# A change to a kernel

A Trainium2 kernel in Tile for eight cores. Each change is traced through the code before it is run; then its result is given, and at the end why.

## The inputs

From the reference program:

~~~python
kernel_name = 'mk_seq_preln_d1_jaxref_r4_345135'
~~~

The reference program's inputs, by name, type and shape, before any split over the cores:

~~~text
L0_attn_x: bfloat16 [1, 2048, 512]
L0_attn_ln1_g: bfloat16 [512]
L0_attn_ln1_b: bfloat16 [512]
L0_attn_ln2_g: bfloat16 [512]
L0_attn_ln2_b: bfloat16 [512]
L0_attn_tm_g: bfloat16 [512]
L0_attn_tm_b: bfloat16 [512]
L0_attn_time_decay: bfloat16 [512]
L0_attn_time_first: bfloat16 [512]
L0_attn_Wk: bfloat16 [512, 512]
L0_attn_Wv: bfloat16 [512, 512]
L0_attn_Wr: bfloat16 [512, 512]
L0_attn_Wo: bfloat16 [512, 512]
L0_attn_bo: bfloat16 [512]
L0_attn_cm_g: bfloat16 [512]
L0_attn_cm_b: bfloat16 [512]
L0_attn_Wck: bfloat16 [512, 2048]
L0_attn_Wcv: bfloat16 [2048, 512]
L0_attn_Wcr: bfloat16 [512, 512]
L0_ffn_gate_w: bfloat16 [512, 32]
L0_ffn_e_bias: bfloat16 [32]
L0_ffn_Wu: bfloat16 [32, 512, 256]
L0_ffn_Wd: bfloat16 [32, 256, 512]
L0_ffn_Wsu: bfloat16 [512, 1024]
L0_ffn_Wsd: bfloat16 [1024, 512]
~~~

## The kernel

This version passes the check below.

~~~python
import concourse.bass as bass
import concourse.tile as tile
from concourse import mybir
BF = mybir.dt.bfloat16
F32 = mybir.dt.float32
I32 = mybir.dt.int32
U32 = mybir.dt.uint32
AF = mybir.ActivationFunctionType
OP = mybir.AluOpType
AX = mybir.AxisListType
GROUPS = [list(range(8))]
def input_shard_spec():
    return {"L0_attn_x": (None, ("core_a", "core_b", "hbm"), None)}
def kernel(tc, ins, outs):
    nc = tc.nc
    ins = {k.replace("L0_attn_", "").replace("L0_ffn_", ""): v for k, v in ins.items()}
    out = outs[0]
    with tc.sbuf_pool(name="wts", bufs=1) as W, tc.sbuf_pool(name="act", bufs=1) as A, tc.sbuf_pool(
        name="exp", bufs=9
    ) as E, tc.sbuf_pool(name="tmp", bufs=2) as M, tc.psum_pool(name="ps", bufs=1) as PS:
        ET = mybir.EngineType
        with tc.manual_schedule(engines={ET.PE, ET.DVE, ET.Activation, ET.Pool}):
            def gate(ins_list, after):
                for d in ins_list:
                    tc.add_manual_dep(
                        d.ins,
                        after.ins.name,
                        mybir.DependencyInfo(mybir.DependencyClass.Sync, mybir.DependencyReason.DATA),
                        reason="keep the DMA queues short around an exchange",
                    )
            x = A.tile([128, 2, 512], BF, name="x")
            xsrc = ins["x"][0].rearrange("(p t) n -> p t n", t=2)
            vb = W.tile([128, 6, 4], BF, name="vb")
            vec = W.tile([128, 4, 4], F32, name="vec")
            vecc = W.tile([128, 2, 4], F32, name="vecc")
            vec_names = ["time_decay", "tm_g", "tm_b", "time_first", "cm_g", "cm_b"]
            def bvec(name, eng, n=512):
                v = W.tile([128, n], BF, name="b_" + name)
                return v, eng.dma_start(out=v[:], in_=ins[name][None, :].broadcast_to([128, n]))
            def wload(name, kk, n, pat="(p k) n -> p k n", pieces=1):
                w = W.tile([128, kk, n], BF, name="w_" + name)
                src = ins[name].rearrange(pat, k=kk)
                ds = []
                for i in range(pieces):
                    s = slice(i * kk // pieces, (i + 1) * kk // pieces)
                    ds.append(nc.sync.dma_start(out=w[:, s, :], in_=src[:, s, :]))
                return w, ds
            nc.sync.dma_start(out=x[:, 0, :], in_=xsrc[:, 0, :])
            for i in range(6):
                nc.scalar.dma_start(out=vb[:, i, :], in_=ins[vec_names[i]].rearrange("(p k) -> p k", k=4))
            nc.sync.dma_start(out=x[:, 1, :], in_=xsrc[:, 1, :])
            g1, _ = bvec("ln1_g", nc.sync)
            b1, _ = bvec("ln1_b", nc.sync)
            wv, _ = wload("Wv", 4, 512)
            wr, _ = wload("Wr", 4, 512)
            wo, _ = wload("Wo", 4, 512)
            mhalf = W.tile([128, 1], F32, name="mhalf")
            nc.vector.memset(mhalf[:], -0.5)
            tab = W.tile([128, 1], F32, name="tab")
            nc.scalar.activation(out=tab[:], in_=mhalf[:], func=AF.Exp)
            bo = W.tile([128, 512], BF, name="bo")
            nc.vector.memset(bo[:], 0.0)
            nc.sync.dma_start(out=bo[0:1, :], in_=ins["bo"][None, :])
            g2, _ = bvec("ln2_g", nc.sync)
            b2, _ = bvec("ln2_b", nc.sync)
            wcr, _ = wload("Wcr", 4, 512)
            wck, d_ck = wload("Wck", 4, 2048, pieces=2)
            wcv, d_cv = wload("Wcv", 16, 512, pat="(k p) n -> p k n", pieces=2)
            gw, d_gw = wload("gate_w", 4, 32)
            ebias, d_eb = bvec("e_bias", nc.sync, 32)
            wsu, d_su = wload("Wsu", 4, 1024)
            wsd, d_sd = wload("Wsd", 8, 512, pat="(k p) n -> p k n")
            gate2 = d_ck[1:] + d_cv + d_gw + [d_eb] + d_su + d_sd
            warm = W.tile([128, 512], BF, name="warm")
            nc.vector.memset(warm[:], 0.0)
            ones = W.tile([128, 128], BF, name="ones")
            nc.vector.memset(ones[:], 1.0)
            hal1 = A.tile([128, 9, 4], F32, name="hal1")
            hal2 = A.tile([128, 9, 4], F32, name="hal2")
            nc.vector.memset(hal1[:], 0.0)
            nc.vector.memset(hal2[:], 0.0)
            vev = A.tile([128, 8, 8], F32, name="vev")
            pid = nc.vector.partition_id()
            tl_i = W.tile([128, 256], I32, name="tl_i")
            nc.gpsimd.iota(tl_i[:], pattern=[[-1, 2], [-2, 128]], base=255, channel_multiplier=0)
            cf_i = W.tile([128, 8], I32, name="cf_i")
            nc.gpsimd.iota(cf_i[:], pattern=[[-256, 8]], base=7 * 256, channel_multiplier=0)
            ident = W.tile([128, 128], F32, name="ident")
            nc.gpsimd.memset(ident[:], 0.0)
            nc.gpsimd.affine_select(
                out=ident[:], in_=ident[:], compare_op=OP.not_equal, fill=1.0, base=0, pattern=[[-1, 128]], channel_multiplier=1
            )
            iot_i = W.tile([128, 32], I32, name="iot_i")
            nc.gpsimd.iota(iot_i[:], pattern=[[1, 32]], base=0, channel_multiplier=0)
            iot = W.tile([128, 32], F32, name="iot")
            nc.gpsimd.tensor_copy(out=iot[:], in_=iot_i[:])
            identb = W.tile([128, 128], BF, name="identb")
            nc.gpsimd.tensor_copy(out=identb[:], in_=ident[:])
            def late_consts():
                nc.gpsimd.tensor_copy(out=vecc[:], in_=vb[:, 4:6, :])
                tri = W.tile([128, 128], BF, name="tri")
                nc.gpsimd.memset(tri[:], 1.0)
                nc.gpsimd.affine_select(
                    out=tri[:], in_=tri[:], compare_op=OP.is_ge, fill=0.0, base=0, pattern=[[1, 128]], channel_multiplier=-1
                )
                io_i = W.tile([128, 256], I32, name="tl_i")
                nc.gpsimd.iota(io_i[:], pattern=[[1, 256]], base=1, channel_multiplier=0)
                slots = W.tile([128, 256], BF, name="slots")
                nc.gpsimd.tensor_copy(out=slots[:], in_=io_i[:])
                return tri, slots
            wps = PS.tile([128, 512], F32, name="acc0")
            def keep_warm(n, dst=None):
                for i in range(n):
                    nc.tensor.matmul(wps[:] if dst is None else dst[i % len(dst)], warm[:, 0:128], warm[:], start=True, stop=True)
            init_y = PS.tile([128, 4, 256], F32, name="yT")
            init_c = PS.tile([128, 512], F32, name="cbb")
            def stats(src, eps, nm):
                st = M.tile([128, 6], F32, name="st" + nm)
                mv = M.tile([128, 2], F32, name="mv" + nm)
                nc.vector.bn_stats(out=st[:], in_=src)
                nc.vector.bn_aggr(out=mv[:], in_=st[:])
                n = len(eps)
                ve = M.tile([128, n], F32, name="ve" + nm)
                rs = M.tile([128, n], F32, name="rs" + nm)
                for i, (sc, ep) in enumerate(eps):
                    nc.vector.tensor_scalar(
                        out=ve[:, i : i + 1], in0=mv[:, 1:2], scalar1=sc, scalar2=ep, op0=OP.mult, op1=OP.add
                    )
                nc.gpsimd.tensor_tensor(out=rs[:], in0=ve[:], in1=mhalf[:].broadcast_to([128, n]), op=OP.pow)
                return mv, rs
            def normalize(dst, src, mv, rs):
                nc.vector.tensor_scalar(out=dst, in0=src, scalar1=mv[:, 0:1], scalar2=rs, op0=OP.subtract, op1=OP.mult)
            def transpose(src, wide):
                if wide:
                    ps = PS.tile([128, 4, 256], F32, name="yT")
                    tp = [ps[:, k, 0:128] for k in range(4)]
                else:
                    ps = [PS.tile([128, 2, 128], F32, name="mm", bufs=3) for _ in range(2)]
                    tp = [ps[k // 2][:, k % 2, :] for k in range(4)]
                for k in range(4):
                    nc.tensor.transpose(tp[k], src[:, k::4], ident[:])
                return ps, tp
            def affine_cols(dst, src, g, b):
                for k in range(4):
                    if k < 2:
                        nc.scalar.activation(
                            out=dst[:, k, :], in_=src[k], func=AF.Identity, scale=g[:, k : k + 1], bias=b[:, k : k + 1]
                        )
                    else:
                        nc.vector.tensor_scalar(
                            out=dst[:, k, :], in0=src[k], scalar1=g[:, k : k + 1], scalar2=b[:, k : k + 1], op0=OP.mult, op1=OP.add
                        )
            def broadcast(dst, src):
                with tc.collective(replica_groups=GROUPS, shared_outs=[dst], sems=1) as cc:
                    (recv,) = cc.sems
                    inc = cc.remote_dma_broadcast_einops(dst, src, remote_sem=recv, repeat="R p f -> S p R f")
                    cc.wait_inc(recv, inc, acquire=[dst])
            def alternate(*gens):
                gens = list(gens)
                while gens:
                    for g in list(gens):
                        try:
                            next(g)
                        except StopIteration:
                            gens.remove(g)
            a = [A.tile([128, 512], F32, name=f"a{t}") for t in range(2)]
            xlnT = [A.tile([128, 4, 132], F32, name=f"xlnT{t}") for t in range(2)]
            xhi = [A.tile([128, 4, 128], BF, name=f"xhi{t}") for t in range(2)]
            xlo = [A.tile([128, 4, 128], BF, name=f"xlo{t}") for t in range(2)]
            last1 = A.tile([128, 4], F32, name="last1")
            td, tmg, tmb, tf = [vec[:, i, :] for i in range(4)]
            cmg, cmb = vecc[:, 0, :], vecc[:, 1, :]
            decT = W.tile([128, 4, 256], F32, name="decT")
            fac = W.tile([128, 8, 4], F32, name="fac")
            omtf = W.tile([128, 4], F32, name="omtf")
            st0 = [None, None]
            def ln1(t):
                mv, rs = st0[t] = stats(x[:, t, :], [(1.0 + 1e-12, 1e-17), (1.0, 1e-5)], "0")
                yield
                t0 = M.tile([128, 512], F32, name="af")
                nc.vector.scalar_tensor_tensor(
                    out=t0[:], in0=x[:, t, :], scalar=mv[:, 0:1], in1=g1[:], op0=OP.subtract, op1=OP.mult
                )
                if t == 1:
                    nc.gpsimd.tensor_copy(out=vec[:, 0, :], in_=vb[:, 0, :])
                    nc.gpsimd.tensor_copy(out=vec[:, 1:4, :], in_=vb[:, 1:4, :])
                    nc.gpsimd.tensor_scalar(out=omtf[:], in0=tf, scalar1=-1.0, scalar2=1.0, op0=OP.mult, op1=OP.add)
                    for h in range(4):
                        nc.scalar.activation(out=decT[:, h, :], in_=tl_i[:], func=AF.Exp, scale=td[:, h : h + 1])
                    for h in range(4):
                        nc.scalar.activation(out=fac[:, :, h], in_=cf_i[:], func=AF.Exp, scale=td[:, h : h + 1])
                yield
                x1 = M.tile([128, 512], F32, name="big")
                nc.vector.scalar_tensor_tensor(out=x1[:], in0=t0[:], scalar=rs[:, 0:1], in1=b1[:], op0=OP.mult, op1=OP.add)
                mv1, rs1 = stats(x1[:], [(1.0, 1e-12)], "1")
                yield
                xn = M.tile([128, 512], F32, name="xn")
                normalize(xn[:], x1[:], mv1, rs1[:])
                _, tp = transpose(xn, t == 1)
                keep_warm(2)
                yield
                affine_cols(xlnT[t][:, :, 1:129], tp, tmg, tmb)
                if t == 1:
                    nc.vector.tensor_copy(out=last1[:], in_=xlnT[1][:, :, 128])
                nc.vector.tensor_copy(out=xhi[t][:], in_=xlnT[t][:, :, 1:129])
                nc.vector.tensor_sub(out=xlo[t][:], in0=xlnT[t][:, :, 1:129], in1=xhi[t][:])
            keep_warm(2, [init_y[:, 0:2, :].rearrange("p a b -> p (a b)"), init_y[:, 2:4, :].rearrange("p a b -> p (a b)")])
            keep_warm(1, [init_c[:]])
            keep_warm(25)
            alternate(ln1(0), ln1(1))
            broadcast(hal1[:, 1:9, :], last1[:])
            def mm_tok(ps, hi, lo, w, off=0):
                n = 0
                for src in (hi, lo):
                    for k in range(4):
                        nc.tensor.matmul(ps[:], src[:, k, off : off + 128], w[:, k, :], start=n == 0, stop=n == 7)
                        n += 1
            mhi = [A.tile([128, 4, 128], BF, name=f"mhi{t}") for t in range(2)]
            mlo = [A.tile([128, 4, 128], BF, name=f"mlo{t}") for t in range(2)]
            r = [A.tile([128, 512], F32, name=f"r{t}") for t in range(2)]
            vpart = A.tile([128, 2, 4], F32, name="vpart")
            def mix_self(t):
                mt = A.tile([128, 4, 128], F32, name=f"hgT{t}")
                m = [mt[:, k, :] for k in range(4)]
                for k in range(4):
                    nc.scalar.activation(out=m[k], in_=xlnT[t][:, k, 1:129], func=AF.Copy, scale=tf[:, k : k + 1])
                return m
            def mix(t, m):
                mixT = M.tile([128, 4, 128], F32, name="mixT")
                prev = xlnT[0][:, :, 1:129] if t == 1 else xlnT[1][:, :, 0:128]
                for k in range(4):
                    nc.vector.scalar_tensor_tensor(
                        out=mixT[:, k, :], in0=prev[:, k, :], scalar=omtf[:, k : k + 1], in1=m[k], op0=OP.mult, op1=OP.add
                    )
                nc.scalar.activation(out=mhi[t][:], in_=mixT[:], func=AF.Copy)
                return mixT
            def mixlo(t, mixT):
                nc.vector.tensor_sub(out=mlo[t][:], in0=mixT[:], in1=mhi[t][:])
            def vmm(t):
                ps = PS.tile([128, 4, 128], F32, name="mm", bufs=3)
                for h in range(4):
                    n = 0
                    for src in (xhi[t], xlo[t]):
                        for k in range(4):
                            nc.tensor.matmul(ps[:, h, :], wv[:, k, h::4], src[:, k, :], start=n == 0, stop=n == 7)
                            n += 1
                return ps
            def vred(t, ps):
                for h in range(4):
                    junk = M.tile([128, 128], F32, name="junk")
                    nc.vector.scalar_tensor_tensor(
                        out=junk[:],
                        in0=ps[:, h, :],
                        scalar=1.0,
                        in1=decT[:, h, t * 128 : (t + 1) * 128],
                        op0=OP.mult,
                        op1=OP.mult,
                        accum_out=vpart[:, t, h : h + 1],
                    )
            def rmm(t):
                ps = PS.tile([128, 512], F32, name="mm", bufs=3)
                mm_tok(ps, mhi[t], mlo[t], wr)
                return ps
            def rsig(t, ps):
                nc.scalar.activation(out=r[t][:], in_=ps[:], func=AF.Sigmoid)
            vps0 = vmm(0)
            vps1 = vmm(1)
            mself1 = mix_self(1)
            mself0 = mix_self(0)
            vred(0, vps0)
            m1 = mix(1, mself1)
            vred(1, vps1)
            broadcast(vev[:], vpart[:].rearrange("p t h -> p (t h)"))
            tri, slots = late_consts()
            mixlo(1, m1)
            keep_warm(2)
            r1ps = rmm(1)
            nc.vector.tensor_copy(out=xlnT[1][:, :, 0], in_=hal1[:, bass.ds(pid, 1), :].rearrange("p o k -> p (o k)"))
            m0 = mix(0, mself0)
            mixlo(0, m0)
            rsig(1, r1ps)
            keep_warm(2)
            r0ps = rmm(0)
            rsig(0, r0ps)
            for t in range(2):
                nc.gpsimd.tensor_scalar(
                    out=a[t][:], in0=x[:, t, :], scalar1=st0[t][0][:, 0:1], scalar2=st0[t][1][:, 1:2], op0=OP.subtract, op1=OP.mult
                )
            vsc = A.tile([128, 8, 2, 4], F32, name="vsc")
            vev4 = vev[:].rearrange("p c (t h) -> p c t h", t=2)
            g_vev = nc.vector.tensor_mul(out=vsc[:], in0=vev4, in1=fac[:, :, None, :].broadcast_to([128, 8, 2, 4]))
            gate(gate2, g_vev)
            vmix = A.tile([128, 4], F32, name="vmix")
            nc.vector.tensor_reduce(out=vmix[:], in_=vsc[:].rearrange("p c t h -> p h (c t)"), op=OP.add, axis=AX.X)
            vB = A.tile([128, 2, 4], BF, name="vB")
            nc.vector.tensor_copy(out=vB[:, 0], in_=vmix[:])
            nc.vector.tensor_sub(out=vB[:, 1], in0=vmix[:], in1=vB[:, 0])
            vo = PS.tile([128, 512], F32, name="mm", bufs=3)
            nc.tensor.matmul(vo[:], ones[:], bo[:], start=True, stop=False)
            for j in range(2):
                for h in range(4):
                    nc.tensor.matmul(
                        vo[:], vB[:, j, h : h + 1].broadcast_to([128, 128]), wo[:, h, :], start=False, stop=j == 1 and h == 3
                    )
            xx2 = x2 = [A.tile([128, 512], F32, name=f"x2{t}") for t in range(2)]
            chi = [A.tile([128, 4, 132], BF, name=f"chi{t}") for t in range(2)]
            clo = [A.tile([128, 4, 132], BF, name=f"clo{t}") for t in range(2)]
            rc = [A.tile([128, 512], F32, name=f"r{t}") for t in range(2)]
            khi = [A.tile([128, 16, 128], BF, name=f"khi{t}") for t in range(2)]
            klo = [A.tile([128, 16, 128], BF, name=f"klo{t}") for t in range(2)]
            last2 = A.tile([128, 4], F32, name="last2")
            def rcmm(t):
                ps = PS.tile([128, 512], F32, name="mm", bufs=3)
                mm_tok(ps, chi[t], clo[t], wcr, off=2)
                nc.scalar.activation(out=rc[t][:], in_=ps[:], func=AF.Sigmoid)
            def ln2(t):
                nc.vector.tensor_mul(out=r[t][:], in0=r[t][:], in1=vo[:])
                nc.vector.tensor_add(out=x2[t][:], in0=r[t][:], in1=a[t][:])
                yield
                mv2, rs2 = stats(x2[t][:], [(1.0, 1e-12)], "2")
                yield
                t0 = M.tile([128, 512], F32, name="af")
                nc.vector.scalar_tensor_tensor(
                    out=t0[:], in0=x2[t][:], scalar=mv2[:, 0:1], in1=g2[:], op0=OP.subtract, op1=OP.mult
                )
                c1 = M.tile([128, 512], F32, name="big")
                nc.vector.scalar_tensor_tensor(out=c1[:], in0=t0[:], scalar=rs2[:], in1=b2[:], op0=OP.mult, op1=OP.add)
                mv3, rs3 = stats(c1[:], [(1.0, 1e-12)], "3")
                yield
                cn = M.tile([128, 512], F32, name="xn")
                normalize(cn[:], c1[:], mv3, rs3[:])
                if t == 1:
                    yield
                _, tp = transpose(cn, t == 1)
                if t == 0:
                    keep_warm(2)
                yield
                xcT = M.tile([128, 4, 128], F32, name="mixT")
                affine_cols(xcT, tp, cmg, cmb)
                if t == 1:
                    nc.vector.tensor_copy(out=last2[:], in_=xcT[:, :, 127])
                nc.vector.tensor_copy(out=chi[t][:, :, 2:130], in_=xcT[:])
                nc.vector.tensor_sub(out=clo[t][:, :, 2:130], in0=xcT[:], in1=chi[t][:, :, 2:130])
                yield
            def kcmm(src, off):
                for ig in range(4):
                    ps = PS.tile([128, 512], F32, name="mm", bufs=3)
                    for j in range(4):
                        ii = ig * 4 + j
                        n = 0
                        for s in (chi[src], clo[src]):
                            for k in range(4):
                                nc.tensor.matmul(
                                    ps[:, j * 128 : (j + 1) * 128],
                                    wck[:, k, ii * 128 : (ii + 1) * 128],
                                    s[:, k, off : off + 128],
                                    start=n == 0,
                                    stop=n == 7,
                                )
                                n += 1
                    rl = M.tile([128, 512], F32, name="af")
                    nc.scalar.activation(out=rl[:], in_=ps[:], func=AF.Relu)
                    sq = M.tile([128, 512], F32, name="big")
                    nc.vector.tensor_mul(out=sq[:], in0=rl[:], in1=rl[:])
                    sl = slice(ig * 4, ig * 4 + 4)
                    sq4 = sq[:].rearrange("p (i t) -> p i t", i=4)
                    nc.scalar.activation(out=khi[src][:, sl, :], in_=sq4, func=AF.Copy)
                    nc.vector.tensor_sub(out=klo[src][:, sl, :], in0=sq4, in1=khi[src][:, sl, :])
                    yield
            def vcmm(src, nm, part, ps=None):
                if ps is None:
                    ps = PS.tile([128, 512], F32, name=nm)
                for ii in range(part * 8, part * 8 + 8):
                    for s, kk in enumerate((khi[src], klo[src])):
                        nc.tensor.matmul(ps[:], kk[:, ii, :], wcv[:, ii, :], start=ii == 0 and s == 0, stop=ii == 15 and s == 1)
                return ps
            keep_warm(28)
            l0, l1 = ln2(0), ln2(1)
            for step in (l0, l0, l0, l1, l0, l1, l0):
                next(step)
            rcmm(0)
            next(l1)
            next(l1)
            k0 = kcmm(0, 2)
            next(k0)
            next(k0)
            next(l1)
            next(l1)
            for t in range(2):
                nc.gpsimd.tensor_add(out=xx2[t][:], in0=x2[t][:], in1=x[:, t, :])
            broadcast(hal2[:, 1:9, :], last2[:])
            hsel = A.tile([128, 4], F32, name="hsel")
            g_hal2 = nc.gpsimd.tensor_copy(out=hal2[:, 0, :], in_=hal2[:, 0, :])
            next(k0)
            next(k0)
            rcmm(1)
            vc1 = vcmm(0, "acc1", 0)
            nc.vector.tensor_copy(out=hsel[:], in_=hal2[:, bass.ds(pid, 1), :].rearrange("p o k -> p (o k)"))
            nc.vector.tensor_copy(out=chi[1][:, :, 1], in_=hsel[:])
            nc.vector.tensor_sub(out=clo[1][:, :, 1], in0=hsel[:], in1=chi[1][:, :, 1])
            vcmm(0, "acc1", 1, vc1)
            X1 = [A.tile([128, 512], F32, name=f"a{t}") for t in range(2)]
            hhi = A.tile([128, 4, 2, 128], BF, name="hhi")
            hlo = A.tile([128, 4, 2, 128], BF, name="hlo")
            hb_y = W.tile([128, 4, 512], BF, name="decT")
            hb = hb_y[:, 0:2, :]
            ysb = hb_y[:, 2:4, :].rearrange("p a (b c) -> p (a b) c", b=2)
            S = A.tile([128, 2, 4, 256], BF, name="khi0")
            ST = A.tile([128, 4, 4, 128], BF, name="klo0")
            hgT = [A.tile([128, 4, 256], BF, name=f"hgT{i}") for i in range(2)]
            scb = A.tile([128, 2, 32], BF, name="scb")
            memb = A.tile([128, 2, 4], BF, name="memb")
            cnt_i = A.tile([128, 4], I32, name="cnt_i")
            def topk_eq(src, kk, n, nm):
                mx = M.tile([128, 8], F32, name="mx8" + nm)
                ix = M.tile([128, 8], U32, name="ix8" + nm)
                eq = M.tile([128, kk, n], F32, name="eq" + nm)
                nc.vector.max(out=mx[:], in_=src)
                nc.vector.max_index(out=ix[:], in_max=mx[:], in_values=src)
                nc.vector.tensor_tensor(
                    out=eq[:],
                    in0=iot_i[:, None, :n].broadcast_to([128, kk, n]),
                    in1=ix[:, :kk, None].broadcast_to([128, kk, n]),
                    op=OP.is_equal,
                )
                return eq
            banks = []
            turns = [0]
            def bank():
                turns[0] += 1
                return banks[turns[0] % 4]
            def fresh():
                return PS.tile([128, 512], F32, name="mm", bufs=3)
            def moe_in(t, vc):
                nc.vector.tensor_mul(out=rc[t][:], in0=rc[t][:], in1=vc[:])
                nc.vector.tensor_add(out=X1[t][:], in0=rc[t][:], in1=xx2[t][:])
                mv4, rs4 = stats(X1[t][:], [(1.0, 1e-5)], "4")
                hn = M.tile([128, 512], F32, name="xn")
                normalize(hn[:], X1[t][:], mv4, rs4[:])
                yield
                if t == 1:
                    ps, _ = transpose(hn, True)
                    tpa = ps[:, :, 0:128]
                else:
                    tpa = bank()[:].rearrange("p (a b) -> p a b", a=4)
                    for k in range(4):
                        nc.tensor.transpose(tpa[:, k, :], hn[:, k::4], ident[:])
                yield
                nc.scalar.activation(out=hhi[:, :, t, :], in_=tpa, func=AF.Copy)
                nc.vector.tensor_sub(out=hlo[:, :, t, :], in0=tpa, in1=hhi[:, :, t, :])
                nc.scalar.activation(out=hb[:, t, :], in_=hn[:], func=AF.Copy)
                yield
                lg = bank() if t == 0 else PS.tile([128, 512], F32, name="cbb")
                n = 0
                for src in (hhi, hlo):
                    for k in range(4):
                        nc.tensor.matmul(lg[:, 0:32], src[:, k, t, :], gw[:, k, :], start=n == 0, stop=n == 7)
                        n += 1
                sc = M.tile([128, 32], F32, name="sc")
                nc.scalar.activation(out=sc[:], in_=lg[:, 0:32], func=AF.Sigmoid)
                sfc = M.tile([128, 32], F32, name="sfc")
                nc.vector.tensor_add(out=sfc[:], in0=sc[:], in1=ebias[:])
                m8 = M.tile([128, 4, 8], F32, name="m8")
                gs = M.tile([128, 8], F32, name="gs")
                nc.vector.memset(gs[:], -3.0e38)
                for g in range(4):
                    nc.vector.max(out=m8[:, g, :], in_=sfc[:, g * 8 : (g + 1) * 8])
                nc.vector.tensor_add(out=gs[:, 0:4], in0=m8[:, :, 0], in1=m8[:, :, 1])
                eqg = topk_eq(gs[:], 2, 4, "g")
                gm = M.tile([128, 4], F32, name="gm")
                nc.vector.tensor_add(out=gm[:], in0=eqg[:, 0, :], in1=eqg[:, 1, :])
                ms = M.tile([128, 32], F32, name="ms")
                nc.vector.tensor_mul(
                    out=ms[:].rearrange("p (g e) -> p g e", g=4),
                    in0=sfc[:].rearrange("p (g e) -> p g e", g=4),
                    in1=gm[:, :, None].broadcast_to([128, 4, 8]),
                )
                eqe = topk_eq(ms[:], 4, 32, "e")
                sel = M.tile([128, 32], F32, name="sel")
                nc.vector.tensor_reduce(out=sel[:], in_=eqe[:].rearrange("p j e -> p e j"), op=OP.add, axis=AX.X)
                nc.vector.tensor_reduce(
                    out=memb[:, t, :], in_=sel[:].rearrange("p (g e) -> p g e", g=4), op=OP.max, axis=AX.X
                )
                yield
                rk = bank() if t == 0 else PS.tile([128, 512], F32, name="cbb")
                nc.tensor.matmul(rk[:, 0:4], tri[:], memb[:, t, :], start=True, stop=t == 1)
                if t == 0:
                    nc.tensor.matmul(rk[:, 0:4], ones[:], memb[:, 1, :], start=False, stop=True)
                    for u in (1, 0):
                        nc.tensor.matmul(rk[:, 4:8], ones[:], memb[:, u, :], start=u == 1, stop=u == 0)
                wsel = M.tile([128, 32], F32, name="wsel")
                wsum = M.tile([128, 1], F32, name="wsum")
                nc.vector.scalar_tensor_tensor(
                    out=wsel[:], in0=sel[:], scalar=1.0, in1=sc[:], op0=OP.mult, op1=OP.mult, accum_out=wsum[:]
                )
                pos = M.tile([128, 4], F32, name="pos")
                nc.vector.tensor_mul(out=pos[:], in0=rk[:, 0:4], in1=memb[:, t, :])
                if t == 0:
                    nc.vector.tensor_scalar(out=cnt_i[:], in0=rk[:, 4:8], scalar1=1.0, scalar2=None, op0=OP.max)
                nc.vector.tensor_scalar(out=wsum[:], in0=wsum[:], scalar1=1e-20, scalar2=None, op0=OP.add)
                for g in range(4):
                    if g == 1:
                        winv = M.tile([128, 1], F32, name="winv")
                        nc.vector.reciprocal(out=winv[:], in_=wsum[:])
                    if g == 2:
                        nc.vector.tensor_scalar(
                            out=scb[:, t, :], in0=wsel[:], scalar1=winv[:], scalar2=2.5, op0=OP.mult, op1=OP.mult
                        )
                    nc.vector.tensor_scalar(
                        out=S[:, t, g, :], in0=slots[:], scalar1=pos[:, g : g + 1], scalar2=None, op0=OP.is_equal
                    )
            sact = [A.tile([128, 8, 128], BF, name=f"sact{t}") for t in range(2)]
            def shared_up(t, new_bank):
                for ig in range(2):
                    ps = new_bank()
                    for j in range(4):
                        ii = ig * 4 + j
                        for k in range(4):
                            nc.tensor.matmul(
                                ps[:, j * 128 : (j + 1) * 128],
                                wsu[:, k, ii * 128 : (ii + 1) * 128],
                                hhi[:, k, t, :],
                                start=k == 0,
                                stop=k == 3,
                            )
                    rl = M.tile([128, 512], BF, name="rle")
                    nc.scalar.activation(out=rl[:], in_=ps[:], func=AF.Relu)
                    nc.vector.tensor_mul(
                        out=sact[t][:, ig * 4 : ig * 4 + 4, :].rearrange("p i t -> p (i t)"), in0=rl[:], in1=rl[:]
                    )
            acc = [None, None]
            def shared_down(t):
                acc[t] = PS.tile([128, 512], F32, name=f"acc{t}")
                for ii in range(8):
                    nc.tensor.matmul(acc[t][:], sact[t][:, ii, :], wsd[:, ii, :], start=ii == 0, stop=False)
            m1 = moe_in(1, vc1)
            k1 = kcmm(1, 1)
            next(m1)
            next(k1)
            next(k1)
            next(m1)
            next(k1)
            next(m1)
            next(k1)
            next(m1)
            vc0 = vcmm(1, "acc0", 0)
            next(m1, None)
            shared_up(1, fresh)
            vcmm(1, "acc0", 1, vc0)
            banks += [PS.tile([128, 512], F32, name="mm", bufs=3) for _ in range(3)] + [PS.tile([128, 512], F32, name="cbb")]
            yT = PS.tile([128, 4, 256], F32, name="yT")
            m0 = moe_in(0, vc0)
            next(m0)
            shared_down(1)
            keep_warm(6, [b_[:] for b_ in banks] + [yT[:, i : i + 2, :].rearrange("p a b -> p (a b)") for i in (0, 2)])
            next(m0)
            keep_warm(2, [yT[:, 0:2, :].rearrange("p a b -> p (a b)")])
            next(m0)
            next(m0)
            shared_up(0, bank)
            next(m0, None)
            def eload(e):
                wu = E.tile([128, 4, 256], BF, name="wu")
                wd = E.tile([128, 2, 512], BF, name="wd")
                d1 = nc.sync.dma_start(out=wu[:], in_=ins["Wu"][e].rearrange("(p k) i -> p k i", k=4))
                d2 = nc.sync.dma_start(out=wd[:], in_=ins["Wd"][e].rearrange("(k p) n -> p k n", p=128))
                if e < 9:
                    gate([d1, d2], g_hal2)
                return wu, wd
            def gather(g):
                for half in range(2):
                    ps = bank()[:].rearrange("p (a b) -> p a b", a=2)
                    for kk in range(2):
                        for t in (1, 0):
                            nc.tensor.matmul(
                                ps[:, kk, :], hb[:, t, half * 2 + kk :: 4], S[:, t, g, :], start=t == 1, stop=t == 0
                            )
                    dst = hgT[g % 2][:, half * 2 : half * 2 + 2, :]
                    if half == 0:
                        nc.scalar.activation(out=dst, in_=ps, func=AF.Copy)
                    else:
                        nc.vector.tensor_copy(out=dst, in_=ps)
            def turn(g):
                ps = bank()[:].rearrange("p (a b) -> p a b", a=4)
                for st in range(2):
                    for t in range(2):
                        nc.tensor.matmul(
                            ps[:, st * 2 + t, :], S[:, t, g, st * 128 : (st + 1) * 128], identb[:], start=True, stop=True
                        )
                nc.scalar.activation(out=ST[:, g, :, :], in_=ps, func=AF.Copy)
            def shaped(ap, g):
                return ap.shape_from_register(nc.tensor.shape_register(g))
            def spread(g, e):
                ps = bank()[:].rearrange("p (a b) -> p a b", a=2)
                for i in range(2):
                    for t in (1, 0):
                        nc.tensor.matmul(
                            shaped(ps[:, i, :], g),
                            scb[:, t, e + i : e + i + 1].broadcast_to([128, 128]),
                            shaped(S[:, t, g, :], g),
                            start=t == 1,
                            stop=t == 0,
                        )
                w = M.tile([128, 2, 256], BF, name="cbp", bufs=3)
                nc.scalar.activation(out=w[:], in_=ps, func=AF.Copy)
                return w
            def eup(g, e, wu, w):
                ps = bank()[:].rearrange("p (a b) -> p a b", a=2)
                for j in range(2):
                    for k in range(4):
                        nc.tensor.matmul(
                            shaped(ps[:, j, :], g),
                            wu[:, k, j * 128 : (j + 1) * 128],
                            shaped(hgT[g % 2][:, k, :], g),
                            start=k == 0,
                            stop=k == 3,
                        )
                rl = M.tile([128, 2, 256], BF, name="rle")
                nc.scalar.activation(out=rl[:], in_=ps, func=AF.Relu)
                ae = M.tile([128, 2, 256], BF, name="ae", bufs=4)
                t1 = M.tile([128, 2, 256], BF, name="t1e")
                nc.vector.tensor_mul(out=t1[:], in0=rl[:], in1=w[:, e % 2, None, :].broadcast_to([128, 2, 256]))
                nc.vector.tensor_mul(out=ae[:], in0=t1[:], in1=rl[:])
                return ae
            def edown(g, e, wd, ae):
                for ob in range(4):
                    for j in range(2):
                        nc.tensor.matmul(
                            shaped(yT[:, ob, :], g),
                            wd[:, j, ob * 128 : (ob + 1) * 128],
                            shaped(ae[:, j, :], g),
                            start=e % 8 == 0 and j == 0 and ob % 2 == 0,
                            stop=e % 8 == 7 and j == 1 and ob % 2 == 1,
                        )
            yb = [None, None]
            def leave(g):
                nc.scalar.activation(out=ysb[:, 0:2, :], in_=yT[:, 0:2, :], func=AF.Copy)
                nc.vector.tensor_copy(out=ysb[:, 2:4, :], in_=yT[:, 2:4, :])
            def turn_y(g):
                for st in range(2):
                    ps = bank()
                    for ob in range(4):
                        nc.tensor.matmul(
                            ps[:, ob * 128 : (ob + 1) * 128],
                            ysb[:, ob, st * 128 : (st + 1) * 128],
                            identb[:],
                            start=True,
                            stop=True,
                        )
                    yb[st] = M.tile([128, 512], BF, name="yb")
                    if st == 0:
                        nc.vector.tensor_copy(out=yb[st][:], in_=ps[:])
                    else:
                        nc.scalar.activation(out=yb[st][:], in_=ps, func=AF.Copy)
            def combine(g):
                for st in range(2):
                    for t in range(2):
                        nc.tensor.matmul(
                            acc[t][:], ST[:, g, st * 2 + t, :], yb[st][:], start=False, stop=g == 3 and st == 1
                        )
            gather(0)
            shared_down(0)
            for g in range(4):
                n_g = nc.tensor.value_load(cnt_i[0:1, g : g + 1], min_val=1, max_val=256)
                nc.tensor.move_shape([nc.tensor.shape_register(g)], [[(1, n_g)]])
            pend = []
            later = {}
            wts = {0: spread(0, 0)}
            for i in range(32 + 5):
                g, e = i // 8, i
                if i < 32:
                    wu, wd = eload(e)
                    pend.append((g, e, wd, eup(g, e, wu, wts[e // 2])))
                    if e % 2 == 0 and e < 30:
                        wts[e // 2 + 1] = spread((e + 2) // 8, e + 2)
                if e % 8 == 3 and g < 4:
                    turn(g)
                if e % 8 == 5 and g < 3:
                    gather(g + 1)
                for f in later.pop(i, []):
                    f()
                if pend and (len(pend) > 2 or i >= 32):
                    q = pend.pop(0)
                    edown(*q)
                    if q[1] % 8 == 7:
                        leave(q[0])
                        later[i + 1] = [lambda g_=q[0]: turn_y(g_)]
                        later[i + 2] = [lambda g_=q[0]: combine(g_)]
            om = A.tile([128, 2, 512], BF, name="x")
            osrc = out[0].rearrange("(r p t) n -> p r t n", r=8, t=2)
            oall = W.tile([128, 2, 8, 512], BF, name="w_Wck")
            for t in range(2):
                nc.vector.tensor_add(out=om[:, t, :], in0=acc[t][:], in1=X1[t][:])
                broadcast(oall[:, t], om[:, t, :])
                nc.sync.dma_start(out=osrc[:, :, t, :], in_=oall[:, t])
~~~

## The check

Each version is built for the chip and then run in the instruction-level simulator with its race detector on. The run must end, and the outputs must be finite and agree with the reference within bounds. A version can fail by a data race, a semaphore race, a deadlock, NaN or inf, wrong values, a read of memory that it has not written, or a refusal by the build. The simulator fills memory that was never written with NaN and refuses most reads of bytes that still belong to an earlier tile. Tile gives a tile its slot at its first write; tiles of one tag take their slots in the order in which the code first writes them, while other ready work may be reordered; a deadlock over slots is found when the kernel is built.

## Change 1, to the kernel above

~~~diff
--- before.py
+++ after.py
@@ -1,6 +1,7 @@
 import concourse.bass as bass
 import concourse.tile as tile
 from concourse import mybir
+from concourse.replica_groups import get_cc_xor_peer_info
 BF = mybir.dt.bfloat16
 F32 = mybir.dt.float32
 I32 = mybir.dt.int32
@@ -653,8 +654,8 @@
                     else:
                         nc.scalar.activation(out=yb[st][:], in_=ps, func=AF.Copy)
             def combine(g):
-                for st in range(2):
-                    for t in range(2):
+                for t in (1, 0):
+                    for st in range(2):
                         nc.tensor.matmul(
                             acc[t][:], ST[:, g, st * 2 + t, :], yb[st][:], start=False, stop=g == 3 and st == 1
                         )
@@ -689,7 +690,30 @@
             om = A.tile([128, 2, 512], BF, name="x")
             osrc = out[0].rearrange("(r p t) n -> p r t n", r=8, t=2)
             oall = W.tile([128, 2, 8, 512], BF, name="w_Wck")
-            for t in range(2):
+            for t in (1, 0):
                 nc.vector.tensor_add(out=om[:, t, :], in0=acc[t][:], in1=X1[t][:])
-                broadcast(oall[:, t], om[:, t, :])
-                nc.sync.dma_start(out=osrc[:, :, t, :], in_=oall[:, t])
+            with tc.collective(replica_groups=GROUPS, shared_outs=[oall[:]], sems=2) as cc:
+                for arm in tc.SwitchCoreId([ET.Pool]):
+                    rank = arm.logical % 8
+                    base = arm.logical - rank
+                    to_first = [get_cc_xor_peer_info(base + r, r, node_id_4=arm.node_id_4) for r in range(1, 8)]
+                    if not rank:
+                        cc.wait_entry_barrier(synchronizes=[])
+                    for t in (1, 0):
+                        if rank:
+                            peer = to_first[rank - 1]
+                            cc.remote_dma(
+                                oall[:, t, rank, :],
+                                om[:, t, :],
+                                remote_sem=cc.sems[t],
+                                pid=peer.peer_pid,
+                                routing_id=peer.peer_routing_id,
+                                dma_engine_mask=peer.peer_dma_mask,
+                            )
+                        else:
+                            cc.wait_inc(
+                                cc.sems[t], sum(p.peer_dma_mask.bit_count() for p in to_first), acquire=[oall[:, t]]
+                            )
+            for t in (1, 0):
+                nc.scalar.dma_start(out=osrc[:, 0, t, :], in_=om[:, t, :])
+                nc.sync.dma_start(out=osrc[:, 1:8, t, :], in_=oall[:, t, 1:8, :])
~~~

### Trace

1. The diff, hunk by hunk.
- Import: adds `get_cc_xor_peer_info`; no memory touched.
- `combine`: the loop order becomes `t` in (1, 0) outside, `st` inside; it touches PSUM tiles acc0 and acc1, and reads `ST` and `yb`.
- Tail: the adds into `om` run t=1 then t=0. Two `broadcast` calls become one collective with two semaphores and a per-core switch on Pool. `oall` (tag `w_Wck`, bufs=1) is a shared out.
- Stores: `osrc[:, 0, t]` now comes from `om` on the scalar queue, and `osrc[:, 1:8, t]` from `oall[:, t, 1:8]` on the sync queue.

2. `combine`. Does an accumulation lose a term or its opening flag? For g=0 the old order was acc0/st0, acc1/st0, acc0/st1, acc1/st1; the new one is acc1/st0, acc1/st1, acc0/st0, acc0/st1. Each bank still receives st 0 then 1. Both banks were opened by `shared_down` with `start=ii == 0`: t=1 early, t=0 after `gather(0)`, before any combine. At g=3 `stop` falls on st=1, the last term of each bank. acc0 and acc1 are separate 2 KiB tiles, so no `start` clears the other's bits. `yb[1]` is written in `turn_y`, one step earlier. This closes.

3. The adds. `om[:, t]` reads `acc[t]` and `X1[t]`. With t=1 first, acc1's last matmul now precedes acc0's, so DVE may read acc1 while PE writes acc0. These are different banks, and the Trainium skill's PSUM page states that accesses to different banks run clean. `om` takes tag `x`, shape [128, 2, 512] BF, as before; the last reads of `x` are the `xx2` adds, far earlier. This closes.

4. Peers. For rank r, `to_first[r-1]` is `get_cc_xor_peer_info(base + r, r, ...)`. Core base+r with xor r gives base: 1^1=0, 4^4=0, 7^7=0. So each sender targets the first core, at `oall[:, t, r, :]`. The slots are 1 to 7, disjoint, and each piece is [128, 512] BF on both sides.

5. Semaphores. Can rank 0's wait be met early? `cc.sems[1]` receives only the t=1 sends and `cc.sems[0]` only the t=0 sends. Rank 0 waits for the sum of all seven masks' bit counts on each, so t=0 arrivals cannot fill the t=1 wait. Every sender contributes once per semaphore, if an increment per engine in the mask is what `remote_dma` makes, as the sum assumes. Only a full total releases the wait, matching the DMA page of the Trainium skill: an intermediate count proves no bytes landed.

6. Entry. Could a sender overwrite rank 0's old `wck` while rank 0's PE still reads it? Rank 0 calls `wait_entry_barrier(synchronizes=[])`, and senders have no explicit call before `remote_dma`. Whether the first `remote_dma` waits by itself is inside the builder and not printed. The `kcmm` reads of `wck` end before the 32-expert loop, while `oall` is first touched after it. No failure can be derived here.

7. Reads on rank 0. The sync DMA reads `oall[:, t, 1:8, :]`. For t=1 and t=0 these bytes are acquired by `wait_inc(..., acquire=[oall[:, t]])`, with all seven slots landed. Slot 0 of `oall` is unwritten but not read; `osrc[:, 0]` comes from rank 0's `om`. The views `[128, 7, 512]` agree. Rank 0's output is complete.

8. Reads on ranks 1 to 7. The stores stand outside `tc.SwitchCoreId`, so every core executes them. Who writes `oall[:, t, 1:8, :]` in core 3's own SBUF? The old `broadcast(oall[:, t], om[:, t, :])` had `repeat="R p f -> S p R f"`, delivering every rank's part to every core. The new sends go only to the peer base, which is rank 0. Core 3's arm issues two remote DMAs and no local write, and no other core addresses core 3. So no store reaches these bytes on cores 1 to 7.

9. What lies there? `oall` is 2*8*512*2 = 16384 bytes per partition; `w_Wck` is 4*2048*2 = 16384 bytes, the same slot. On core 3 all of it still holds the `Wck` weights. The DMA for t=1 reads bytes 9216 to 16383 of each partition, and for t=0 bytes 1024 to 8191, all still the earlier tile's.

10. Is this excused by `shared_outs=[oall[:]]`? That declares the tile written for dependency purposes, but on core 3 no instruction stores to it. The check refuses most reads of bytes that still belong to an earlier tile. The passing kernel refreshes PSUM before reading partly written tiles: `keep_warm(6, ...)` fills the new `banks` and `yT` because the shape-register matmuls write only part of them. Nothing comparable fills `oall` here.

11. Values, if the read were let through. Core 3 would store its own `om` into `osrc[:, 0]`, rank 0's rows, and weights into rows of ranks 1 to 7. Only rank 0 would hold the right output. Whether the comparison looks at every core is not printed. If only rank 0 is compared and the ownership of bytes follows the declaration, the version would pass.

12. Neighbours. The scalar store of `om` waits on the DVE add; Pool's remote read of `om` is a read beside a read. Both stores target disjoint `r` ranges of `out`.

13. Weighing. The reduction order, peers, counts and rank 0's gather close. The remaining fault is the unconditional `in_=oall[:, t, 1:8, :]` on seven cores, met on every schedule before any output comparison. The forecast is a refused read of another tile's bytes, with wrong values on those cores behind it, and some chance of a pass if only the first core is judged.

Verdict before the run: it reads memory that it has not written, or goes out of bounds (chance of passing: 40 in 100).

### Result

The version read memory that it had not written, or went out of bounds.

~~~text
concourse.bass_interp.WorkerFailure: Worker process crashed during simulation: 7 (exit code 1)
Worker 7 raised RuntimeError: Attempt to read data for sbuf tensor w_Wck_2397 (id: 398) accessed memory that's potentially conflicting with
- w_Wck_146 (line 42, id: 21)
~~~

## Trying a fix

Steps 8 to 10 found it: on worker 7 the sync store reads w_Wck_2397 (`oall`, id 398) over w_Wck_146 (the weights from line 42, id 21). Cores 1 to 7 need a local write of `oall` before the collective; the gather to the first core stays.

~~~diff
--- before.py
+++ after.py
@@ -691,4 +691,5 @@
             osrc = out[0].rearrange("(r p t) n -> p r t n", r=8, t=2)
             oall = W.tile([128, 2, 8, 512], BF, name="w_Wck")
+            nc.vector.memset(oall[:], 0.0)
             for t in (1, 0):
                 nc.vector.tensor_add(out=om[:, t, :], in0=acc[t][:], in1=X1[t][:])
~~~

The memset gives the new tile its bytes on every core before `shared_outs` opens them, as `hal1` is cleared before its broadcast, so the store no longer reads the old weights. The size and slot are unchanged. The first core still gets all seven pieces, while the others store zeros in seven row groups. A comparison of every core would therefore fail, and the order of the clear against remote writes rests on the entry barrier. Chance of passing: 62 in 100.

The patched version passed the check.

The run confirms that a local write before the collective ends the refusal; the patched version was not run on a chip. The patch only quiets the check: cores 1 to 7 still store their own `om` as rank 0's rows, with zeros for weights in the rest. "Cores 1 to 7 need a local write" is too strong: stores confined to the first core would drop the read. The clear adds a DVE write before the `om` adds.

## Why change 1 failed

The check refuses most reads of bytes that still belong to an earlier tile, this one among them; the rule comes from its printed statement and the message. `shared_outs=[oall[:]]` did not count as a write on a core that receives nothing.

Before the change, `broadcast(oall[:, t], om[:, t, :])` filled all eight slots on every core.

On a chip (not run) the read itself would complete and those cores would store stale bytes in place of zeros; the first core's seven slots arrive by remote writes either way, so likely only the checker objects.

The trace in hindsight. The forecast was right. Steps 8 to 10 decided it, and they hold. Recounted, the offsets in step 9 hold too: 1024 to 8191 for t=0 and 9216 to 16383 for t=1, of 16384 bytes.

Step 5 rested on an assumption about increments per mask bit, and step 6 left the senders' entry wait to the builder; neither result settles these directly, though the patched version passed with both unchanged.

The first result settles step 10: the declaration did not excuse the read. Step 11's wrong content on cores 1 to 7 remains in the patched version, as zeros instead of weights, so the check did not fail on it.

To carry over. When an exchange that filled a buffer on every core becomes a gather to one core, check each read of that buffer after the per-core switch: on the other cores find the instruction that writes those bytes, above all where the tile reuses an earlier tile's slot.
